# A change to a kernel

A Trainium2 kernel in raw Bass. Each change is traced through the code before it is run; then its result is given, and at the end why.

## The reference

~~~python
import numpy as np
import jax
import jax.numpy as jnp
def _softmax(x, axis=-1):
    return jax.nn.softmax(x, axis=axis)
def _gelu(x):
    return jax.nn.gelu(x, approximate=True)
def _silu(x):
    return jax.nn.silu(x)
def _sigmoid(x):
    return jax.nn.sigmoid(x)
def _layernorm(x, axis=-1, eps=1e-05):
    m = jnp.mean(x, axis=axis, keepdims=True)
    v = jnp.var(x, axis=axis, keepdims=True)
    return (x - m) / jnp.sqrt(v + eps)
def _scatter_add(tgt, idx, src, axis=0):
    return tgt.at[idx].add(src)
def _segment_sum(src, seg, n):
    return jax.ops.segment_sum(src, seg, n)
kernel_name = 'mk_metaformer_d1_conv_nchw384_r2_755444'
def setup_inputs(seed: int=0):
    np.random.seed(seed)
    _w = jnp.asarray
    def _rec_inputs():
        import jax
        import jax.numpy as jnp
        _gk = jax.random.key(seed)
        x = -0.0002221 + 1 * jax.random.normal(jax.random.fold_in(_gk, 1), (16, 192, 32, 32), jnp.float32)
        return x
    x = _rec_inputs()
    def _L0_conv_setup():
        import jax, jax.numpy as jnp
        import numpy as np
        STRIDE = 1
        PAD = 3
        def _dwconv(x, w, stride, pad):
            C = x.shape[1]
            return jax.lax.conv_general_dilated(x, w, window_strides=(stride, stride), padding=[(pad, pad), (pad, pad)], dimension_numbers=('NCHW', 'OIHW', 'NCHW'), feature_group_count=C)
        key = jax.random.key(seed)
        k1, k2 = jax.random.split(key)
        x = jax.random.normal(k1, (16, 192, 32, 32), dtype=jnp.float32)
        k_sz = 7
        fan_out = 1 * k_sz * k_sz
        std = np.sqrt(2.0 / fan_out).astype(np.float32)
        weight = jax.random.normal(k2, (192, 1, k_sz, k_sz), dtype=jnp.float32) * std
        return {'x': x, 'weight': weight}
    _L0_conv_all = _L0_conv_setup()
    _L0_conv_in = {k: v for k, v in _L0_conv_all.items() if k in ('weight',)}
    del _L0_conv_all
    def _L0_ffn_setup():
        import jax, jax.numpy as jnp
        import numpy as np
        NUM_GROUPS = 5
        EPS = 1e-05
        QB = 128.0
        def _binarize_weights_groupwise(W):
            n_out = W.shape[0]
            gs = n_out // NUM_GROUPS
            Wb = jnp.zeros_like(W)
            for g in range(NUM_GROUPS):
                wg = W[g * gs:(g + 1) * gs]
                z = wg - wg.mean()
                ste = z + jax.lax.stop_gradient(jnp.sign(z) - z)
                Wb = Wb.at[g * gs:(g + 1) * gs].set(ste)
            return Wb
        def _quantize_activations_groupwise(x):
            n = x.shape[0]
            gs = n // NUM_GROUPS
            xq = jnp.zeros_like(x)
            for g in range(NUM_GROUPS):
                ag = x[g * gs:(g + 1) * gs]
                gamma = jnp.max(jnp.abs(ag))
                xq = xq.at[g * gs:(g + 1) * gs].set(jnp.clip(ag * QB / (gamma + EPS), -QB + EPS, QB - EPS))
            return xq
        def _bitlinear(x, W, b):
            Wb = _binarize_weights_groupwise(W)
            y = jnp.einsum('btc,oc->bto', x, Wb) + b
            return _quantize_activations_groupwise(y)
        key = jax.random.key(seed)
        k1, k2, k3, k4, k5 = jax.random.split(key, 5)
        B, T, C = (10, 1024, 192)
        H = 4 * C
        lim1 = 1.0 / np.sqrt(C)
        lim2 = 1.0 / np.sqrt(H)
        x = jax.random.normal(k1, (B, T, C), dtype=jnp.float32)
        W1 = jax.random.uniform(k2, (H, C), minval=-lim1, maxval=lim1, dtype=jnp.float32)
        b1 = jax.random.uniform(k3, (H,), minval=-lim1, maxval=lim1, dtype=jnp.float32)
        W2 = jax.random.uniform(k4, (C, H), minval=-lim2, maxval=lim2, dtype=jnp.float32)
        b2 = jax.random.uniform(k5, (C,), minval=-lim2, maxval=lim2, dtype=jnp.float32)
        return {'x': x, 'W1': W1, 'b1': b1, 'W2': W2, 'b2': b2}
    _L0_ffn_all = _L0_ffn_setup()
    _L0_ffn_in = {k: v for k, v in _L0_ffn_all.items() if k in ('W1', 'b1', 'W2', 'b2')}
    del _L0_ffn_all
    return {'x': x, 'L0_conv_weight': _L0_conv_in['weight'], 'L0_ffn_W1': _L0_ffn_in['W1'], 'L0_ffn_b1': _L0_ffn_in['b1'], 'L0_ffn_W2': _L0_ffn_in['W2'], 'L0_ffn_b2': _L0_ffn_in['b2']}
def reference(x, L0_conv_weight, L0_ffn_W1, L0_ffn_b1, L0_ffn_W2, L0_ffn_b2):
    import jax
    import jax.numpy as jnp
    def _L0_conv_ref(x, weight):
        import jax, jax.numpy as jnp
        import numpy as np
        STRIDE = 1
        PAD = 3
        def _dwconv(x, w, stride, pad):
            C = x.shape[1]
            return jax.lax.conv_general_dilated(x, w, window_strides=(stride, stride), padding=[(pad, pad), (pad, pad)], dimension_numbers=('NCHW', 'OIHW', 'NCHW'), feature_group_count=C)
        w_sym = (weight + jnp.rot90(weight, k=1, axes=(2, 3)) + jnp.rot90(weight, k=2, axes=(2, 3)) + jnp.rot90(weight, k=3, axes=(2, 3))) * 0.25
        return _dwconv(x, w_sym, STRIDE, PAD)
    def _L0_ffn_ref(x, W1, b1, W2, b2):
        import jax, jax.numpy as jnp
        import numpy as np
        NUM_GROUPS = 5
        EPS = 1e-05
        QB = 128.0
        def _binarize_weights_groupwise(W):
            n_out = W.shape[0]
            gs = n_out // NUM_GROUPS
            Wb = jnp.zeros_like(W)
            for g in range(NUM_GROUPS):
                wg = W[g * gs:(g + 1) * gs]
                z = wg - wg.mean()
                ste = z + jax.lax.stop_gradient(jnp.sign(z) - z)
                Wb = Wb.at[g * gs:(g + 1) * gs].set(ste)
            return Wb
        def _quantize_activations_groupwise(x):
            n = x.shape[0]
            gs = n // NUM_GROUPS
            xq = jnp.zeros_like(x)
            for g in range(NUM_GROUPS):
                ag = x[g * gs:(g + 1) * gs]
                gamma = jnp.max(jnp.abs(ag))
                xq = xq.at[g * gs:(g + 1) * gs].set(jnp.clip(ag * QB / (gamma + EPS), -QB + EPS, QB - EPS))
            return xq
        def _bitlinear(x, W, b):
            Wb = _binarize_weights_groupwise(W)
            y = jnp.einsum('btc,oc->bto', x, Wb) + b
            return _quantize_activations_groupwise(y)
        h = _bitlinear(x, W1, b1)
        h = jax.nn.gelu(h, approximate=False)
        out = _bitlinear(h, W2, b2)
        return out
    def _gn(v, G=32, eps=1e-05):
        B_, C_, H_, W_ = v.shape
        g = v.reshape(B_, G, C_ // G, H_, W_)
        m = jnp.mean(g, axis=(2, 3, 4), keepdims=True)
        s = jnp.var(g, axis=(2, 3, 4), keepdims=True)
        return ((g - m) / jnp.sqrt(s + eps)).reshape(v.shape)
    def _ln_c(v, eps=1e-06):
        m = jnp.mean(v, axis=1, keepdims=True)
        s = jnp.var(v, axis=1, keepdims=True)
        return (v - m) / jnp.sqrt(s + eps)
    def _ln_t(v, eps=1e-05):
        m = jnp.mean(v, axis=-1, keepdims=True)
        s = jnp.var(v, axis=-1, keepdims=True)
        return (v - m) / jnp.sqrt(s + eps)
    def _to_tokens(v):
        B_, C_, H_, W_ = v.shape
        return v.reshape(B_, C_, H_ * W_).transpose(0, 2, 1)
    def _from_tokens(t, like):
        B_, C_, H_, W_ = like.shape
        return t.transpose(0, 2, 1).reshape(B_, C_, H_, W_)
    x = x + _L0_conv_ref(_ln_c(x), L0_conv_weight)
    t = _to_tokens(x)
    t = t + _L0_ffn_ref(_ln_t(t), L0_ffn_W1, L0_ffn_b1, L0_ffn_W2, L0_ffn_b2)
    x = _from_tokens(t, x)
    return x
_drawn_inputs = setup_inputs
def setup_inputs(seed=0):
    import zlib
    import numpy as np
    out = dict(_drawn_inputs(seed))
    spreads = {}
    factors = {'L0_ffn_b1': 8.0, 'L0_ffn_b2': 8.0}
    for name, (base, spread) in spreads.items():
        noise = np.random.default_rng([zlib.crc32(name.encode()), seed]).standard_normal(out[name].shape)
        drawn = base * np.exp(spread * noise) if base else spread * noise
        out[name] = jnp.asarray(drawn.astype(out[name].dtype))
    for name, factor in factors.items():
        out[name] = (out[name] * factor).astype(out[name].dtype)
    return out
~~~

## The kernel

This version passes the check below. Parts that the changes do not touch are left out, as marked.

~~~python
import concourse.bass as bass
from concourse import mybir
from contextlib import ExitStack
F32 = mybir.dt.float32
F16 = mybir.dt.float16
ALU = mybir.AluOpType
ACT = mybir.ActivationFunctionType
AX = mybir.AxisListType
RMAX = bass.bass_isa.ReduceOp.max
P = 128
B, C, H, W = 16, 192, 32, 32
PIX = H * W
HID = 4 * C
KS, PAD = 7, 3
GROUPS = 5
C1 = C - P
HALF = PIX // 2
QTR = HALF // 2
RB = 4
NB = H // RB
NN = B * NB
PAIRS = B // 2
SG = 16
NSG = C // SG
BLK = NN * SG
CG, CU = 4, 2
NCG, NCU = C // CG, C // CU
UW = 64
WW = 3 * CU * P
# ... lines 30 to 32 left out
MT = HID // P
MH = MT // 2
RP1 = HID // GROUPS // 3
RP2 = C // GROUPS
# ... lines 37 to 56 stand in the diff
    ctx = ExitStack()
    with ctx:
        arena = ctx.enter_context(nc.sbuf_tensor("arena", [P, ARENA], F32))
        def view(at, words, dt=F32):
            v = arena[:, at:at + words]
            return v if dt == F32 else v.bitcast(dt)
        def sb(name, shape, dt=F32):
            return ctx.enter_context(nc.sbuf_tensor(name, shape, dt))
        def sem(name):
            return ctx.enter_context(nc.semaphore(name))
        kz_d = nc.dram_tensor("kz_d", (RB, NCU, 3 * CU * UW * RB), F32).ap()
        park_d = nc.dram_tensor("park_d", (2 * (B - KEPT), P, RB * C), F32).ap()
        X1 = view(0, NN * C).rearrange("p (n c) -> p n c", n=NN)
        XB = NN * C
        XN = view(XB, C * NN).rearrange("p (c n) -> p c n", c=C)
# ... lines 72 to 84 stand in the diff
        w2w = view(at, GROUPS * HID).rearrange("p (g n) -> p g n", g=GROUPS)
        assert at + GROUPS * HID <= XB + 6 * BLK
# ... lines 87 to 115 stand in the diff
        wmean = sb("wmean", [P, 2 * GROUPS])
        am = sb("am", [P, GT])
        am2 = sb("am2", [P, GT])
        gm = sb("gm", [P, 10])
        bank = [ctx.enter_context(nc.psum_tensor(f"bank{i}", [P, 512], F32)) for i in range(8)]
# ... lines 121 to 127 stand in the diff
        tA, tB = bank[4], bank[5]
        xA, xB = bank[6], bank[7]
        consts = sem("consts"); zeroed = sem("zeroed"); ld_k = sem("ld_k"); ker_step = sem("ker_step")
# ... lines 131 to 137 stand in the diff
        conv = sem("conv"); cev = [sem(f"cev{i}") for i in range(2)]
# ... lines 139 to 149 stand in the diff
        st_o = [sem(f"st_o{i}") for i in range(Y2R)]; st_f15 = sem("st_f15")
        block = ctx.enter_context(nc.Block())
        def x1half(h, parked):
            return X1[:, RB * h:RB * h + RB, :] if parked is None or h < 2 * KEPT else parked
        def by_rows(o):
            return o.rearrange("p (r w) -> p w r", r=RB)[:, ::-1, :]
        def yslot(u):
# ... lines 157 to 162 stand in the diff
            return BUFS[:u + 1].count(BUFS[u])
        def user_before(u):
            return max((k for k in range(u) if BUFS[k] == BUFS[u]), default=-1)
        def mean1(k):
            return SM[:, 2 * NB * (k % 3):2 * NB * (k % 3 + 1)]
        def var1(k):
# ... lines 169 to 174 stand in the diff
        def taken(i):
            return batch_of(i) + 1
        @block.sync
        def _(sp):
            sp.dma_start(kraw, cw.rearrange("(p s) o a b -> p (s o) a b", s=2)).then_inc(ld_k, 16)
            def load_x(k):
                t = nat[k % 2]
                sp.dma_start(t[:, 0:2, :], x[2 * k:2 * k + 2, 0:P, :].rearrange("b c n -> c b n")).then_inc(ld_x[k % 2], 16)
                for e in range(2):
# ... lines 184 to 198 stand in the diff
                    dst = WB[BUFS[u]][r * W:(r + 1) * W, d0:d1, :, :].rearrange("p d c m -> p (d c) m")
                    sp.dma_start(dst, src).then_inc(ld_wb[BUFS[u]], 16)
            sp.wait_ge(st_ker, 16 * RB)
            sp.wait_ge(tr1, NB * PAIRS)
            for u in range(NCU):
                if u >= 4:
                    sp.wait_ge(conv, 8 if BUFS[u] >= 4 and user_before(u) < 0 else user_before(u) + 1)
                load_bands(u)
            for e in range(2):
                sp.wait_ge(cev[e], NCG // 2)
# ... lines 209 to 221 stand in the diff
                for e in range(2):
                    at = half * HALF + e * QTR
                    sp.dma_start(out[b, P:C, at:at + QTR], Y2[e * C1:(e + 1) * C1, slot, HALF:OW]).then_inc(done, 16)
# ... lines 225 to 246 stand in the diff
        @block.gpsimd
        def _(pool):
            def diagonal(m):
                pool.affine_select(out=m, in_=m, compare_op=ALU.not_equal, fill=1.0, base=0,
                                   pattern=[[-1, P]], channel_multiplier=1).then_inc(consts, 1)
# ... lines 252 to 260 stand in the diff
            pool.memset(ones, 1.0).then_inc(consts, 1)
            pool.tensor_scalar(perm.rearrange("p (w r) -> p r w", r=RB)[:, :, ::-1],
                               identf[:, :].rearrange("p (r w) -> p r w", r=RB), 1.0, None, ALU.mult).then_inc(consts, 1)
# ... lines 264 to 275 left out
            for s in range(FT + LAGF):
                if 1 <= s <= FT and s % GT == 0:
# ... lines 278 to 283 stand in the diff
                    pool.partition_all_reduce(gm[:, 7:8], gm[:, 6:7], P, RMAX).then_inc(gall2, 1)
        @block.scalar
        def _(act):
            act.dma_start(b1s[:, :], b1.rearrange("(m p) -> p m", p=P), allow_slow_non_contiguous=True).then_inc(ld_b, 16)
            act.dma_start(b2s[:, 0:1], b2[0:P].rearrange("(p o) -> p o", o=1)).then_inc(ld_b, 16)
            for e in range(2):
                act.dma_start(b2s[e * C1:(e + 1) * C1, 1:2], b2[P:C].rearrange("(p o) -> p o", o=1)).then_inc(ld_b, 16)
            act.wait_ge(consts, 4)
            def bring(k):
# ... lines 293 to 300 stand in the diff
                    act.activation(X1[:, n:n + NB + 1:NB, :], bank[t % 8][:, 0:2 * C].rearrange("p (b c) -> p b c", b=2),
                                   ACT.Copy).then_inc(ev_x, 1)
            def deviation(k):
                act.wait_ge(var, k + 1)
                v = var1(k)
# ... lines 306 to 315 stand in the diff
                last.then_inc(xnA, 1)
            for k in range(PAIRS + 2):
                if k < PAIRS:
# ... lines 319 to 323 left out
            def conv_out(g):
                act.wait_ge(conv, 2 * (g + 1))
                dst, src = conv_out_parts(g)
# ... lines 327 to 348 left out
            def deviation2(k):
                a, z = BATCH[k]
                cols = slice(a * NB, z * NB)
                act.wait_ge(var, PAIRS + k + 1)
                act.activation(VR[:, cols], VR[:, cols], ACT.Sqrt, bias=eps[:, 1:2],
                               scale=1.0 / (C * XSC * XSC)).then_inc(sd, 1)
# ... lines 355 to 361 left out
            def hidden(s, m):
                c = s * MT + m
                act.wait_ge(mm1, c + 1)
                if m == 0:
# ... lines 366 to 372 stand in the diff
                               ACT.Identity, bias=b1s[:, m:m + 1], scale=1.0).then_inc(ev1, 1)
            def gelus(u, part):
# ... lines 375 to 380 stand in the diff
                elif u >= Y2R - 2:
                    act.wait_ge(st_f15, 48 * (u - Y2R + 3))
                act.wait_ge(mm2[0], u + 1)
                act.activation(Y2[:, u % Y2R, 0:HALF], m2a[:, :], ACT.Identity, bias=b2s[:, 0:1], scale=1.0).then_inc(ev2, 1)
                act.wait_ge(mm2[1], u + 1)
                act.activation(Y2[:, u % Y2R, HALF:OW], m2b[:, 0:QTR], ACT.Identity, bias=b2s[:, 1:2], scale=1.0).then_inc(ev2, 1)
            for s in range(-2, FT + LAGF):
# ... lines 388 to 394 stand in the diff
                    if 0 <= s < FT:
                        hidden(s, m)
                    if m == 1 and 0 <= s + 1 < FT:
# ... lines 398 to 409 stand in the diff
            dve.wait_ge(ld_k, 16)
            rev = slice(None, None, -1)
# ... lines 412 to 428 left out
            for s in range(2):
                for r in range(RB):
                    for d, (t0, t1) in enumerate(kz_rows(r)):
                        if t1 > t0:
                            a = r + KS - RB * d
# ... lines 434 to 439 stand in the diff
            def merge(kk, st, df, sm, vr):
                dve.wait_ge(bn, have(kk + 1))
                v.tensor_tensor(out=df, in0=st[:, :, 1], in1=st[:, :, 4], op=ALU.subtract).then_inc(mom, 1)
                v.tensor_tensor(out=sm, in0=st[:, :, 1], in1=st[:, :, 4], op=ALU.add).then_inc(mom, 1)
                v.tensor_tensor(out=vr, in0=st[:, :, 2], in1=st[:, :, 5], op=ALU.add).then_inc(mom, 1)
                dve.wait_ge(mom, 4 * kk + 3)
                v.tensor_tensor(out=df, in0=df, in1=df, op=ALU.mult).then_inc(mom, 1)
                dve.wait_ge(mom, 4 * kk + 4)
                v.scalar_tensor_tensor(out=vr, in0=df, scalar=float(C // 4), in1=vr, op0=ALU.mult, op1=ALU.add).then_inc(vsum, 1)
                v.tensor_scalar(sm, sm, -0.5, None, ALU.mult).then_inc(var, 1)
# ... lines 450 to 457 left out
            def normal1(k):
                mul, add = var1(k), mean1(k)
                dve.wait_ge(sd, k + 1)
                v.reciprocal(mul, mul).then_inc(rs, 1)
# ... lines 462 to 473 stand in the diff
                    stats1(k)
# ... lines 475 to 488 left out
            def weight_copies(part):
                dve.wait_ge(prep_t, part + 1)
                n = GROUPS * 3 * RP1
                if part == 0:
                    for dst in (W1A, W1M, W1Q):
                        v.memset(dst[:, n:], 0.0).then_inc(prep_done, 1)
                    for dst, src, ch in ((W1A, t1a, slice(0, P)), (W1Q, t1b, slice(0, P)), (W1M, t1a, slice(0, C1)),
                                         (W1M, t1b, slice(C1, P))):
                        o = dst[ch, 0:n].rearrange("p (g q r) -> p g r q", g=GROUPS, r=3)
                        i = src[ch, :].rearrange("p (g r q) -> p g r q", g=GROUPS, r=3)[:, :, :, 0:RP1]
                        v.tensor_copy(o, i).then_inc(prep_done, 1)
                else:
                    v.memset(W2T[:, :, GROUPS * RP2:], 0.0).then_inc(prep_done, 1)
# ... lines 502 to 525 stand in the diff
                dve.wait_ge(sd, PAIRS + k + 1)
                v.reciprocal(VR[:, cols], VR[:, cols]).then_inc(rs, 1)
                dve.wait_ge(rs, PAIRS + k + 1)
                v.tensor_tensor(out=SM[:, cols], in0=SM[:, cols], in1=VR[:, cols], op=ALU.mult).then_inc(nm, 1)
            def normal(h):
# ... lines 531 to 540 stand in the diff
                last.then_inc(tnv, 1)
            def token_low(h):
                t = TT[:, h % 2, :, :]
                dve.wait_ge(thi, 2 * h + 2)
# ... lines 545 to 550 stand in the diff
                if u % GT == GT - 1:
# ... lines 552 to 572 left out
            def final(u):
# ... lines 574 to 586 left out
                v.scalar_tensor_tensor(out=y[:, 0:HALF], in0=y[:, 0:HALF], scalar=-CLIP, in1=xA[:, :], op0=ALU.max, op1=ALU.add)
                v.scalar_tensor_tensor(out=y[:, HALF:OW], in0=y[:, HALF:OW], scalar=-CLIP, in1=xB[:, 0:QTR],
                                       op0=ALU.max, op1=ALU.add).then_inc(fin, 1)
# ... lines 590 to 610 stand in the diff
                    largest2(s - LAGE)
        @block.tensor
        def _(pe):
            t = nc.tensor
            pe.wait_ge(consts, 2)
            for k in range(PAIRS):
                pe.wait_ge(ld_x[k % 2], 48 * (k // 2 + 1))
                for j in range(NB):
# ... lines 619 to 622 left out
                    cols = slice(j * P, (j + 1) * P)
# ... lines 624 to 631 left out
            def conv_group(g):
                if g >= 4:
                    pe.wait_ge(cev[g % 2], (g - 4) // 2 + 1)
                dst, src = cps[g % 4], X1[:, :, g * CG:(g + 1) * CG]
                t.matmul(dst[:, :].rearrange("p (c n) -> p n c", c=CG), perm, src, start=True, stop=False)
                for c in range(CG):
# ... lines 638 to 644 left out
                    for db in (0, 1, -1):
                        lo, hi = max(0, -db), min(NB, NB - db)
                        last = t.matmul(ps[:, :, lo:hi], WB[BUFS[u]][:, 1 - db, e, :], xn[:, :, lo + db:hi + db],
# ... lines 648 to 650 left out
            for g in range(NCG):
# ... lines 652 to 655 left out
                if g == 43:
                    pe.wait_ge(prep_sign, GROUPS)
                    pe.wait_ge(prep_mean, 2)
                    for q in range(GROUPS):
                        for r in range(3):
                            c = (3 * q + r) * 64
# ... lines 662 to 673 stand in the diff
                    t.transpose(by_rows(xA[:, jj * P:(jj + 1) * P]), x1[:, jj, 0:P], identf[:, :])
                for jj in range(2):
                    t.transpose(by_rows(xB[:, jj * P:(jj + 1) * P]), x1[:, 2 + jj, C1:C], identf[:, :])
                for jj in range(2):
                    last = t.transpose(by_rows(xB[0:C1, jj * P:(jj + 1) * P]), x1[:, jj, P:C], identf[:, :])
                last.then_inc(xps, 1)
            def tokens(h):
# ... lines 681 to 683 left out
                for jj in range(RB):
                    last = t.transpose(by_rows(tA[:, jj * P:(jj + 1) * P]), TN[:, h % 2, jj, 0:P], identf[:, :])
                last.then_inc(trP, 1)
                for jj in range(RB):
                    last = t.transpose(by_rows(tB[:, jj * P:(jj + 1) * P]), TN[:, h % 2, jj, C1:C], identf[:, :])
# ... lines 689 to 699 left out
                t.matmul(o, W1Q[:, fs], TT[:, s % 2, 2, :], start=False, stop=True).then_inc(mm1, 1)
# ... lines 701 to 723 stand in the diff
                        x_back(FT + half, None)
                    continue
                u = s - LAGF
                if 0 <= u < FT:
                    pe.wait_ge(f15, 4)
                    if u:
# ... lines 730 to 739 stand in the diff
                    if 0 <= s < FT:
                        hidden(s, m)
                    if 0 <= u < FT:
# ... lines 743 to 760 left out
~~~

## The check

Each version is built for the chip and then run in the instruction-level simulator with its race detector on. The run must end, and the outputs must be finite and agree with the reference within bounds. A version can fail by a data race, a semaphore race, a deadlock, NaN or inf, wrong values, a read of memory that it has not written, or a refusal by the build. The simulator fills memory that was never written with NaN and refuses most reads of bytes that still belong to an earlier tile. The race detector takes semaphore waits and drains, with what follows from them, as order. Queue order serves between TensorE's matmuls and transposes, except in the row-tile case below; on another engine it does not order a compute instruction's write after an earlier compute instruction's read, whatever the distance. It also counts as data races, when nothing orders them, two engines on one PSUM bank and 32-partition quadrant, reads included; two matmuls from different row tiles of one tiling mode into one bank and quadrant; and two Pool instructions in which different Q7 cores both read or both write the same 16 partitions, the cores being counted from each operand's start partition. A wait on an engine's compute instruction covers its earlier compute instructions. Most reads of SBUF or PSUM bytes last written under another tensor's name are refused, padding included.

## Change 1, to the kernel above

~~~diff
--- before.py
+++ after.py
@@ -37,20 +37,22 @@
 FT = (B // GROUPS * GROUPS) * 2
 GT = FT // GROUPS
 OW = HALF + QTR
-WTN = 3 * HID // 2 + MT * C
+WTN = (3 * HID + MT * C) // 2
 PREP = 14
 ARENA = 52544
-YR, Y2R = 8, 8
+YR, Y2R = 9, 8
 YC = 3
-KEPT = 6
+KEPT = 4
 LAGA = GT
-LAG2 = LAGA + 1
+LAGH = LAGA + 1
+LAG2 = LAGH + 1
 LAGE = LAG2 + 1
 LAGF = LAGE + GT
-VBLK = 3
-BATCH = ((0, 1), (1, 3), (6, 8), (8, 10), (3, 6), (10, 12), (12, 15))
-BSTEP = (-2, -1, 0, 1, 2, 3, 4)
-FREED = {3: 3, 4: 4, 5: 6, 6: 7, 7: 7}
+MH = MT // 2
+VBLK = {k: (0, 1, 2, 3, 8, 9, 10) if k < PAIRS - 2 else tuple(range(9)) for k in range(PAIRS)}
+BATCH = ((0, 2), (2, 6), (6, 10), (10, 12), (12, 15))
+BSTEP = (-2, -1, 0, 1, 2)
+FREED = {3: 2, 4: 3, 5: 3, 6: 4, 7: 5, 8: 5}
 FIRST = 12
 BUFS = [u % 4 if u < FIRST else (4, 5, 0, 1, 2, 3)[(u - FIRST) % 6] for u in range(NCU)]
 def build(nc, x, cw, w1, b1, w2, b2, out):
@@ -72,13 +74,13 @@
         R = XB + C * NN
         PW = 3 * PIX
         nat = [view(at, PW).rearrange("p (s n) -> p s n", s=3) for at in (XB - 2 * NB * C, R)]
-        KZ = view(R - 6144, 6144)[0:C // 2].rearrange("p (r d s u t) -> p r d s u t", r=RB, d=3, s=2, u=UW)
+        KZ = view(5 * 2 * NB * C, 6144)[0:C // 2].rearrange("p (r d s u t) -> p r d s u t", r=RB, d=3, s=2, u=UW)
         wb_at = [R + i * WW for i in range(4)] + [XB, XB + WW]
         WB = [view(at, WW).rearrange("p (d c m) -> p d c m", d=3, c=CU) for at in wb_at]
-        at = XB + BLK
+        at = XB + 2 * WW
         WT = view(at, WTN)
         W1A, W1M, W1Q = [WT[:, i * HID // 2:(i + 1) * HID // 2].bitcast(F16) for i in range(3)]
-        W2T = WT[:, 3 * HID // 2:WTN].rearrange("p (m c) -> p m c", m=MT)
+        W2T = WT[:, 3 * HID // 2:WTN].bitcast(F16).rearrange("p (m c) -> p m c", m=MT)
         at += WTN
         w1w = view(at, GROUPS * 3 * C).rearrange("p (g n) -> p g n", g=GROUPS)
         at += GROUPS * 3 * C
@@ -87,29 +89,35 @@
         w1s = [w1w[:, g, 0:3 * C // 2].bitcast(F16).rearrange("p (r c) -> p r c", r=3) for g in range(GROUPS)]
         w2s = [w2w[:, g, 0:HID // 2].bitcast(F16).rearrange("p (m f) -> p m f", m=MT) for g in range(GROUPS)]
         TT = view(XB, 2 * 3 * HALF // 2, F16).rearrange("p (r k n) -> p r k n", r=2, k=3)
-        assert 3 * HALF <= BLK
-        at = XB + BLK + WTN
+        assert 3 * HALF <= 2 * WW
+        at = XB + 2 * WW + WTN
         TN = view(at, 2 * RB * C).rearrange("p (r j c) -> p r j c", r=2, j=RB)
         at += 2 * RB * C
         Y2 = view(at, Y2R * OW).rearrange("p (r n) -> p r n", r=Y2R)
+        ST2 = view(at, 4 * NB * 6).rearrange("p (n k) -> p n k", n=4 * NB)
+        DF2 = view(at + 4 * NB * 6, 4 * NB)
         at += Y2R * OW
-        X1L = [view(at + i * C * NB, C * NB).rearrange("p (n c) -> p n c", n=NB) for i in range(2)]
-        at += 2 * C * NB
-        X1F = [view(at + i * C * RB, C * RB).rearrange("p (n c) -> p n c", n=RB) for i in range(2)]
+        XL = [view(at + i * C * RB, C * RB).rearrange("p (n c) -> p n c", n=RB) for i in range(3)]
+        at += 3 * C * RB
+        XF = [view(at + i * C * RB, C * RB).rearrange("p (n c) -> p n c", n=RB) for i in range(2)]
         at += 2 * C * RB
+        HI = view(at, MT * HALF, F16).rearrange("p (r m n) -> p r m n", r=2, m=MT)
+        SA = view(at, NN * 6).rearrange("p (n k) -> p n k", n=NN)
+        assert at >= XB + 7 * BLK and at + NN * 6 <= XB + 8 * BLK
+        at += MT * HALF
         YB = at
         at = ARENA - 2 * P - P // 2
         assert YB + YC * MT * HALF <= at and R + PW <= at and R + 4 * WW <= at
         perm, ones, ident = view(at, P), view(at + P, P), view(at + 2 * P, P // 2, F16)
         KK = 2 * KS * KS
-        kraw, kacc = [view(7 * 2 * NB * C - (2 - k) * KK, KK)[0:C // 2].rearrange("p (s a b) -> p s a b", s=2, a=KS)
+        kraw, kacc = [view(5 * 2 * NB * C - (2 - k) * KK, KK)[0:C // 2].rearrange("p (s a b) -> p s a b", s=2, a=KS)
                       for k in range(2)]
         identf = sb("identf", [P, P])
         b1s = sb("b1s", [P, MT])
         b2s = sb("b2s", [P, 2])
         eps = sb("eps", [P, 2])
-        ST = sb("ST", [P, 3 * NB, 6])
-        DF = sb("DF", [P, 3 * NB])
+        ST = sb("ST", [P, 2 * NB, 6])
+        DF = sb("DF", [P, 2 * NB])
         SM = sb("SM", [P, NN])
         VR = sb("VR", [P, NN])
         wsum = sb("wsum", [P, 2 * GROUPS])
@@ -121,7 +129,7 @@
         cps = bank[0:4]
         t1a = bank[4][:, 0:480].bitcast(F16)
         t1b = bank[5][:, 0:480].bitcast(F16)
-        t2 = [bank[6 + m // 3][:, (m % 3) * 96:(m % 3) * 96 + 95].bitcast(F16).rearrange("p (g q) -> p g q", g=GROUPS)
+        t2 = [bank[2 + m // 3][:, (m % 3) * 96:(m % 3) * 96 + 95].bitcast(F16).rearrange("p (g q) -> p g q", g=GROUPS)
               for m in range(MT)]
         m1p = bank[0:2]
         m2a, m2b = bank[2], bank[3]
@@ -131,7 +139,7 @@
         st_ker = sem("st_ker")
         ld_x = [sem(f"ld_x{i}") for i in range(2)]
         tr1 = sem("tr1"); ev_x = sem("ev_x")
-        bn = sem("bn"); mom = sem("mom"); vsum = sem("vsum"); var = sem("var")
+        bn = sem("bn"); mom = sem("mom"); bnA = sem("bnA"); momA = sem("momA"); mix = sem("mix"); vsum = sem("vsum"); var = sem("var")
         sd = sem("sd"); rs = sem("rs"); nm = sem("nm")
         xnA = sem("xnA"); xnV = sem("xnV"); blank = sem("blank")
         ld_wb = [sem(f"ld_wb{i}") for i in range(6)]
@@ -139,11 +147,11 @@
         ld_w = sem("ld_w"); ld_b = sem("ld_b"); bias_step = sem("bias_step")
         prep_sum = sem("prep_sum"); prep_tot = sem("prep_tot"); prep_mean = sem("prep_mean")
         prep_sign = sem("prep_sign"); prep_t = sem("prep_t"); prep_done = sem("prep_done")
-        st_pk = sem("st_pk"); ld_l = [sem(f"ld_l{i}") for i in range(2)]; ld_f = [sem(f"ld_f{i}") for i in range(2)]
+        st_pk = [sem(f"st_pk{k}") for k in range(PAIRS)]; ld_l = [sem(f"ld_l{i}") for i in range(3)]; ld_f = [sem(f"ld_f{i}") for i in range(2)]
         tnv = sem("tnv"); trP = sem("trP"); trQ = sem("trQ"); thi = sem("thi"); tlo = sem("tlo")
         mm1 = sem("mm1"); ev1 = sem("ev1"); amx = sem("amx")
         gmx = sem("gmx"); gall = sem("gall"); gsc_t = sem("gsc_t"); gsc = sem("gsc")
-        gelu = sem("gelu")
+        gelu = sem("gelu"); hiA = sem("hiA"); hiV = sem("hiV"); lo2 = sem("lo2")
         mm2 = [sem("mm2a"), sem("mm2b")]; ev2 = sem("ev2"); amx2 = sem("amx2")
         gmx2 = sem("gmx2"); gall2 = sem("gall2"); gsc2_t = sem("gsc2_t"); gsc2 = sem("gsc2")
         xps = sem("xps"); clipd = sem("clipd"); fin = sem("fin"); f15 = sem("f15")
@@ -157,6 +165,11 @@
             r = u % YR
             at = YB + r * MT * HALF if r < YC else KEPT * NB * C + (r - YC) * MT * HALF
             return view(at, MT * HALF).rearrange("p (g n) -> p g n", n=QTR)
+        def low_half(u, m0, m1):
+            y = yslot(u)[:, 2 * m0:2 * m1, :].bitcast(F16)
+            return y.rearrange("p g (n e) -> p g n e", e=2)[:, :, :, 0]
+        def hib(u, m0, m1):
+            return HI[:, u % 2, m0:m1, :].rearrange("p m (h n) -> p (m h) n", n=QTR)
         def conv_out_parts(g):
             return X1[:, :, g * CG:(g + 1) * CG], cps[g % 4][:, :].rearrange("p (c n) -> p n c", c=CG)
         def uses(u):
@@ -169,6 +182,7 @@
             return VR[:, 2 * NB * (k % 3):2 * NB * (k % 3 + 1)]
         def kz_rows(r):
             return [(max(0, r + 1 - RB * d), min(RB, r + 1 + KS - RB * d)) for d in range(3)]
+        KZ_USED = [(1 if r == RB - 1 else 0, 2 if r == 0 else 3) for r in range(RB)]
         KER_STEPS = 7 + 2 * sum(z > a for r in range(RB) for a, z in kz_rows(r)) + 1
         def batch_of(i):
             return next(k for k, (a, z) in enumerate(BATCH) if a <= i < z)
@@ -184,15 +198,17 @@
                     sp.dma_start(t[e * C1:(e + 1) * C1, 2, :], x[2 * k + e, P:C, :]).then_inc(ld_x[k % 2], 16)
             load_x(0)
             load_x(1)
-            sp.wait_ge(ker_step, KER_STEPS)
-            for r in range(RB):
-                sp.dma_start(kz_d[r], KZ[:, r, :, :, :, :].rearrange("p d s u t -> p (d s u t)")).then_inc(st_ker, 16)
             for k in range(2, PAIRS):
                 sp.wait_ge(tr1, NB * (k - 1))
                 load_x(k)
+                if k == 3:
+                    sp.wait_ge(ker_step, KER_STEPS)
+                    for r, (d0, d1) in enumerate(KZ_USED):
+                        sp.dma_start(kz_d[r, :, d0 * CU * UW * RB:d1 * CU * UW * RB],
+                                     KZ[:, r, d0:d1, :, :, :].rearrange("p d s u t -> p (d s u t)")).then_inc(st_ker, 16)
             def load_bands(u):
                 for r in range(RB):
-                    d0, d1 = (1 if r == RB - 1 else 0), (2 if r == 0 else 3)
+                    d0, d1 = KZ_USED[r]
                     win = CU * UW * RB
                     src = bass.AP(kz_d.tensor, ((r * NCU + u) * 3 + d0) * win,
                                   [[RB, W], [UW * RB, CU * (d1 - d0)], [1, P]])
@@ -209,13 +225,11 @@
             for k in range(KEPT // 2, PAIRS):
                 a = 4 * (k - KEPT // 2)
                 sp.dma_start(park_d[a:a + 4].rearrange("h p m -> p h m"), X1[:, 2 * NB * k:2 * NB * (k + 1), :]
-                             .rearrange("p (h n) c -> p h (n c)", h=4)).then_inc(st_pk, 16)
-            def bring(i):
-                h = 2 * (i - KEPT)
-                sp.dma_start(X1L[i % 2].rearrange("p (h n) c -> p h (n c)", h=2),
-                             park_d[h:h + 2].rearrange("h p m -> p h m")).then_inc(ld_l[i % 2], 16)
-            def bring_half(h):
-                sp.dma_start(X1F[h % 2].rearrange("p n c -> p (n c)"), park_d[h - 2 * KEPT]).then_inc(ld_f[h % 2], 16)
+                             .rearrange("p (h n) c -> p h (n c)", h=4)).then_inc(st_pk[k], 16)
+            def bring_on(h):
+                sp.dma_start(XL[h % 3].rearrange("p n c -> p (n c)"), park_d[h - 2 * KEPT]).then_inc(ld_l[h % 3], 16)
+            def bring_back(h):
+                sp.dma_start(XF[h % 2].rearrange("p n c -> p (n c)"), park_d[h - 2 * KEPT]).then_inc(ld_f[h % 2], 16)
             def store(u, slot, done):
                 b, half = u // 2, u % 2
                 sp.dma_start(out[b, 0:P, half * HALF:(half + 1) * HALF], Y2[:, slot, 0:HALF]).then_inc(done, 16)
@@ -225,22 +239,24 @@
             for h in range(2):
                 sp.wait_ge(f15, 2 * (h + 1))
                 store(FT + h, Y2R - 2 + h, st_f15)
-            sp.wait_ge(st_pk, 16 * (PAIRS - KEPT // 2))
-            bring(KEPT)
-            bring(KEPT + 1)
-            bring_half(2 * KEPT)
-            bring_half(2 * KEPT + 1)
+            sp.wait_ge(st_pk[KEPT // 2], 16)
+            for h in range(2 * KEPT, 2 * KEPT + 3):
+                bring_on(h)
+            bring_back(2 * KEPT)
+            bring_back(2 * KEPT + 1)
+            for k in range(KEPT // 2 + 1, PAIRS):
+                sp.wait_ge(st_pk[k], 16)
             for s in range(FT + LAGF + 2):
-                i = KEPT + 2 + (s - 2 * KEPT) // 2
-                if s >= 2 * KEPT and s % 2 == 0 and i < B - 1:
-                    sp.wait_ge(tnv, 2 * (i - 2) + 2)
-                    bring(i)
+                h = s + 1
+                if 2 * KEPT + 3 <= h < FT:
+                    sp.wait_ge(tnv, h - 2)
+                    bring_on(h)
                 u = s - LAGF - 1
                 if 0 <= u < FT:
                     sp.wait_ge(fin, u + 1)
                     store(u, u % Y2R, st_o[u % Y2R])
                     if 2 * KEPT <= u < FT - 2:
-                        bring_half(u + 2)
+                        bring_back(u + 2)
             for r in range(Y2R):
                 sp.wait_ge(st_o[r], 48 * len(range(r, FT, Y2R)))
             sp.wait_ge(st_f15, 96)
@@ -252,9 +268,9 @@
             pool.memset(identf[:, :], 0.0).then_inc(consts, 1)
             pool.wait_ge(consts, 1)
             diagonal(identf[:, :])
-            pool.memset(view(R - 6144, 6144), 0.0).then_inc(zeroed, 1)
             pool.memset(eps[:, 0:1], 1e-6).then_inc(consts, 1)
             pool.memset(eps[:, 1:2], 1e-5 / (XSC * XSC)).then_inc(consts, 1)
+            pool.memset(view(5 * 2 * NB * C, 6144), 0.0).then_inc(zeroed, 1)
             pool.memset(ident, 0.0).then_inc(consts, 1)
             pool.wait_ge(consts, 5)
             diagonal(ident)
@@ -278,6 +294,12 @@
                     g = s // GT - 1
                     pool.wait_ge(gmx, g + 1)
                     pool.partition_all_reduce(gm[:, 1:2], gm[:, 0:1], P, RMAX).then_inc(gall, 1)
+                u = s - LAGH
+                if 0 <= u < FT:
+                    for e, done in enumerate((hiA, hiV)):
+                        pool.wait_ge(done, u + 1)
+                        pool.tensor_tensor(out=low_half(u, e * MH, (e + 1) * MH), in0=yslot(u)[:, e * MT:(e + 1) * MT, :],
+                                           in1=hib(u, e * MH, (e + 1) * MH), op=ALU.subtract).then_inc(lo2, 1)
                 u = s - LAGE
                 if 0 <= u < FT and u % GT == GT - 1:
                     pool.wait_ge(gmx2, u // GT + 1)
@@ -293,8 +315,10 @@
                 for j in range(NB):
                     t = NB * k + j
                     act.wait_ge(tr1, t + 1)
-                    if t == NB * (PAIRS - 2):
+                    if t == NB * 4:
                         act.wait_ge(ker_step, KER_STEPS)
+                    if t == NB * 5:
+                        act.wait_ge(st_ker, 16 * RB)
                     if t == NB * (PAIRS - 1):
                         act.wait_ge(tr1, NB * (PAIRS - 1))
                     n = 2 * NB * k + j
@@ -306,10 +330,8 @@
                 act.activation(v, v, ACT.Sqrt, bias=eps[:, 0:1], scale=1.0 / C).then_inc(sd, 1)
             def normal1(k):
                 act.wait_ge(nm, k + 1)
-                if k == 0:
-                    act.wait_ge(st_ker, 16 * RB)
                 for n in range(2 * NB):
-                    if n % NB >= VBLK:
+                    if n not in VBLK[k]:
                         b = 2 * NB * k + n
                         last = act.activation(XN[:, :, b], X1[:, b, :], ACT.Identity, bias=mean1(k)[:, n:n + 1],
                                               scale=var1(k)[:, n:n + 1])
@@ -366,7 +388,7 @@
                     if s >= YR:
                         act.wait_ge(mm2[1], s - YR + 1)
                     elif s >= YC:
-                        act.wait_ge(st_pk, 16 * (PAIRS - KEPT // 2))
+                        act.wait_ge(st_pk[KEPT // 2 + s - YC], 16)
                         act.wait_ge(f15, 4)
                         act.wait_ge(var, PAIRS + FREED[s])
                 act.activation(yslot(s)[:, 2 * m:2 * m + 2, :], m1p[c % 2][:, :].rearrange("p (h n) -> p h n", h=2),
@@ -375,6 +397,11 @@
                 act.wait_ge(gsc, u // GT + 1)
                 y = yslot(u)[:, 4 * part:4 * part + 4, :]
                 act.activation(y, y, ACT.Gelu, scale=gm[:, 5:6]).then_inc(gelu, 1)
+            def high(u):
+                act.wait_ge(gelu, 3 * (u + 1))
+                if u >= 2:
+                    act.wait_ge(mm2[1], u - 1)
+                act.activation(hib(u, 0, MH), yslot(u)[:, 0:MT, :], ACT.Copy).then_inc(hiA, 1)
             def result(u):
                 if u >= Y2R:
                     act.wait_ge(st_o[u % Y2R], 48 * (u // Y2R))
@@ -388,7 +415,11 @@
                 if s == -2:
                     x_alone(0)
                     x_alone(1)
+                if s == -2:
+                    deviation2(0)
                 u, first = s - LAGA, (s - LAGA) % GT == 0
+                if 0 <= s - LAGH < FT:
+                    high(s - LAGH)
                 if 0 <= s - LAGE < FT:
                     result(s - LAGE)
                 for m in range(MT):
@@ -398,12 +429,12 @@
                         token_high(s + 1)
                     if m % 2 and 0 <= u < FT and not first:
                         gelus(u, m // 2)
+                    for k in range(1, len(BATCH)):
+                        if BSTEP[k] + 1 == s and m == 3:
+                            deviation2(k)
                 if 0 <= u < FT and first:
                     for part in range(3):
                         gelus(u, part)
-                for k in range(len(BATCH)):
-                    if BSTEP[k] == s:
-                        deviation2(k)
         @block.vector
         def _(dve):
             v = nc.vector
@@ -434,6 +465,7 @@
                             rows = kacc[:, s, a - t1 + 1:a - t0 + 1, :].rearrange("p a b -> p b a")
                             v.tensor_copy(KZ[:, r, d, s, W - 1 - PAD:W + PAD, t0:t1], rows[:, :, rev]).then_inc(ker_step, 1)
             v.memset(wsum[:, :], 0.0).then_inc(ker_step, 1)
+            MIX = 15
             def have(kk):
                 k = max(0, kk - PAIRS)
                 return min(kk, PAIRS) * 2 * NB + sum(q - p for p, q in BATCH[:k]) * NB
@@ -462,12 +494,9 @@
                 dve.wait_ge(rs, k + 1)
                 v.tensor_tensor(out=add, in0=add, in1=mul, op=ALU.mult).then_inc(nm, 1)
                 dve.wait_ge(nm, k + 1)
-                if k == 0:
-                    dve.wait_ge(st_ker, 16 * RB)
-                for n in range(2 * NB):
-                    if n % NB < VBLK:
-                        b = 2 * NB * k + n
-                        last = v.tensor_scalar(XN[:, :, b], X1[:, b, :], mul[:, n:n + 1], add[:, n:n + 1], ALU.mult, ALU.add)
+                for n in VBLK[k]:
+                    b = 2 * NB * k + n
+                    last = v.tensor_scalar(XN[:, :, b], X1[:, b, :], mul[:, n:n + 1], add[:, n:n + 1], ALU.mult, ALU.add)
                 last.then_inc(xnV, 1)
             for k in range(PAIRS + 1):
                 if k < PAIRS:
@@ -502,24 +531,63 @@
                     for m in range(MT):
                         v.tensor_copy(W2T[:, m, 0:GROUPS * RP2].rearrange("p (g q) -> p g q", g=GROUPS),
                                       t2[m]).then_inc(prep_done, 1)
+            def lower_statistics(a, z):
+                for n in range(a, z):
+                    v.bn_stats(SA[:, n, :], X1[:, n, 0:P]).then_inc(bnA, 1)
+            per = NN // 8
             for g in range(NCG):
                 if g % 2:
                     dve.wait_ge(conv, 2 * (g + 1))
                     dst, src = conv_out_parts(g)
                     v.tensor_copy(dst, src).then_inc(cev[1], 1)
+                if g == 32:
+                    for e in range(2):
+                        dve.wait_ge(cev[e], P // CG // 2)
+                if 32 <= g < 48 and g % 2:
+                    lower_statistics((g - 32) // 2 * per, ((g - 32) // 2 + 1) * per)
                 if g == 33:
                     weight_sums()
                 if g == 37:
                     weight_means()
                 if g == 45:
                     weight_copies(0)
-            weight_copies(1)
             def statistics(k):
                 a, z = BATCH[k]
                 for n in range(a * NB, z * NB):
-                    v.bn_stats(ST[:, n - a * NB, :], X1[:, n, :]).then_inc(bn, 1)
-                cols, m = slice(a * NB, z * NB), (z - a) * NB
-                merge(PAIRS + k, ST[:, 0:m, :], DF[:, 0:m], SM[:, cols], VR[:, cols])
+                    v.bn_stats(ST2[:, n - a * NB, :], X1[:, n, P:C]).then_inc(bn, 1)
+                n0, n1, m = a * NB, z * NB, (z - a) * NB
+                sa, sb_, sm, vr, df = SA[:, n0:n1, :], ST2[:, 0:m, :], SM[:, n0:n1], VR[:, n0:n1], DF2[:, 0:m]
+                at = MIX * k
+                if k == 0:
+                    dve.wait_ge(bnA, NN)
+                dve.wait_ge(bn, have(PAIRS + k + 1))
+                v.tensor_tensor(out=sa[:, :, 0], in0=sa[:, :, 1], in1=sa[:, :, 4], op=ALU.add).then_inc(mix, 1)
+                v.tensor_tensor(out=sb_[:, :, 0], in0=sb_[:, :, 1], in1=sb_[:, :, 4], op=ALU.add).then_inc(mix, 1)
+                v.tensor_tensor(out=sa[:, :, 3], in0=sa[:, :, 1], in1=sa[:, :, 4], op=ALU.subtract).then_inc(mix, 1)
+                v.tensor_tensor(out=sb_[:, :, 3], in0=sb_[:, :, 1], in1=sb_[:, :, 4], op=ALU.subtract).then_inc(mix, 1)
+                v.tensor_tensor(out=vr, in0=sa[:, :, 2], in1=sa[:, :, 5], op=ALU.add).then_inc(mix, 1)
+                v.tensor_tensor(out=df, in0=sb_[:, :, 2], in1=sb_[:, :, 5], op=ALU.add).then_inc(mix, 1)
+                dve.wait_ge(mix, at + 4)
+                v.tensor_tensor(out=sa[:, :, 3], in0=sa[:, :, 3], in1=sa[:, :, 3], op=ALU.mult).then_inc(mix, 1)
+                v.tensor_tensor(out=sb_[:, :, 3], in0=sb_[:, :, 3], in1=sb_[:, :, 3], op=ALU.mult).then_inc(mix, 1)
+                v.tensor_tensor(out=sa[:, :, 1], in0=sa[:, :, 0], in1=sb_[:, :, 0], op=ALU.subtract).then_inc(mix, 1)
+                v.scalar_tensor_tensor(out=sm, in0=sa[:, :, 0], scalar=2.0, in1=sb_[:, :, 0], op0=ALU.mult,
+                                       op1=ALU.add).then_inc(mix, 1)
+                dve.wait_ge(mix, at + 7)
+                v.scalar_tensor_tensor(out=vr, in0=sa[:, :, 3], scalar=float(P // 4), in1=vr, op0=ALU.mult,
+                                       op1=ALU.add).then_inc(mix, 1)
+                dve.wait_ge(mix, at + 8)
+                v.scalar_tensor_tensor(out=df, in0=sb_[:, :, 3], scalar=float(C1 // 4), in1=df, op0=ALU.mult,
+                                       op1=ALU.add).then_inc(mix, 1)
+                dve.wait_ge(mix, at + 9)
+                v.tensor_tensor(out=sa[:, :, 1], in0=sa[:, :, 1], in1=sa[:, :, 1], op=ALU.mult).then_inc(mix, 1)
+                dve.wait_ge(mix, at + 10)
+                v.tensor_scalar(sm, sm, -1.0 / 6.0, None, ALU.mult).then_inc(mix, 1)
+                dve.wait_ge(mix, at + 12)
+                v.tensor_tensor(out=vr, in0=vr, in1=df, op=ALU.add).then_inc(mix, 1)
+                dve.wait_ge(mix, at + 15)
+                v.scalar_tensor_tensor(out=vr, in0=sa[:, :, 1], scalar=P * C1 / (4 * C), in1=vr, op0=ALU.mult,
+                                       op1=ALU.add).then_inc(var, 1)
             def scales(k):
                 a, z = BATCH[k]
                 cols = slice(a * NB, z * NB)
@@ -531,10 +599,10 @@
                 i, half = h // 2, h % 2
                 dve.wait_ge(nm, PAIRS + taken(i))
                 if i >= KEPT:
-                    dve.wait_ge(ld_l[i % 2], 16 * ((i - KEPT) // 2 + 1))
+                    dve.wait_ge(ld_l[h % 3], 16 * ((h - 2 * KEPT) // 3 + 1))
                 if h >= 2:
                     dve.wait_ge(trQ, h - 1)
-                x1 = x1half(h, X1L[i % 2][:, half * RB:(half + 1) * RB, :])
+                x1 = x1half(h, XL[h % 3])
                 for jj in range(RB):
                     n = RB * h + jj
                     last = v.tensor_scalar(TN[:, h % 2, jj, :], x1[:, jj, :], VR[:, n:n + 1], SM[:, n:n + 1], ALU.mult, ALU.add)
@@ -545,6 +613,11 @@
                 v.tensor_tensor(out=t[:, 2, :], in0=tB[:, :], in1=t[:, 1, :], op=ALU.subtract).then_inc(tlo, 1)
                 dve.wait_ge(tlo, 2 * h + 1)
                 v.tensor_tensor(out=t[0:C1, 1, :], in0=tA[0:C1, :], in1=t[0:C1, 0, :], op=ALU.subtract).then_inc(tlo, 1)
+            def high(u):
+                dve.wait_ge(gelu, 3 * (u + 1))
+                if u >= 2:
+                    dve.wait_ge(mm2[1], u - 1)
+                v.tensor_copy(hib(u, MH, MT), yslot(u)[:, MT:2 * MT, :]).then_inc(hiV, 1)
             def largest(u):
                 dve.wait_ge(ev1, MT * (u + 1))
                 v.tensor_reduce(am[:, u % GT:u % GT + 1], yslot(u), AX.XY, ALU.max, apply_absolute_value=True).then_inc(amx, 1)
@@ -590,21 +663,25 @@
             for e in range(2):
                 dve.wait_ge(cev[e], NCG // 2)
             for s in range(-2, FT + LAGF):
+                for k in range(1, len(BATCH)):
+                    if BSTEP[k] + 2 == s:
+                        scales(k)
+                if 0 <= s + 1 < FT:
+                    token_low(s + 1)
+                if 0 <= s - LAGH < FT:
+                    high(s - LAGH)
+                if s >= -1 and s + 2 < FT:
+                    normal(s + 2)
                 if 1 <= s <= FT:
                     largest(s - 1)
-                if 0 <= s + 1 < FT:
-                    token_low(s + 1)
-                for k in range(len(BATCH)):
-                    if BSTEP[k] + 1 == s and k:
-                        scales(k)
-                if s >= -1 and s + 2 < FT:
-                    normal(s + 2)
                 for k in range(len(BATCH)):
                     if BSTEP[k] == s:
                         statistics(k)
                 if s == -2:
                     scales(0)
                     normal(0)
+                if s == -1:
+                    weight_copies(1)
                 if 0 <= s - LAGF < FT:
                     final(s - LAGF)
                 if 0 <= s - LAGE < FT:
@@ -662,12 +739,6 @@
                             t.transpose(t1a[:, c:c + RP1], w1s[q][0:RP1, r, 0:P], ident[0:RP1, 0:RP1])
                             last = t.transpose(t1b[:, c:c + RP1], w1s[q][0:RP1, r, C1:C], ident[0:RP1, 0:RP1])
                     last.then_inc(prep_t, 1)
-                if g == 45:
-                    pe.wait_ge(prep_sign, 2 * GROUPS)
-                    for m in range(MT):
-                        for q in range(GROUPS):
-                            last = t.transpose(t2[m][:, q, :], w2s[q][0:RP2, m, :], ident[0:RP2, 0:RP2])
-                    last.then_inc(prep_t, 1)
             def x_back(h, parked):
                 x1 = x1half(h, parked)
                 for jj in range(RB):
@@ -701,23 +772,29 @@
             def lower(u, m):
                 if m == 0 and u >= 1:
                     pe.wait_ge(ev2, 2 * u)
-                if m % 2 == 0:
-                    pe.wait_ge(gelu, 3 * u + m // 2 + 1)
-                last = t.matmul(m2a[:, :], W2T[:, m, 0:P], yslot(u)[:, 2 * m:2 * m + 2, :].rearrange("p e n -> p (e n)"),
-                                start=(m == 0), stop=(m == MT - 1))
+                if m % MH == 0:
+                    pe.wait_ge(lo2, 2 * u + m // MH + 1)
+                o = m2a[:, :].rearrange("p (h n) -> p h n", h=2)
+                for n, src in enumerate((hib(u, m, m + 1), low_half(u, m, m + 1))):
+                    last = t.matmul(o, W2T[:, m, 0:P], src, start=(m == n == 0), stop=(m == MT - 1 and n == 1))
                 if m == MT - 1:
                     last.then_inc(mm2[0], 1)
             def upper(u):
                 for m in range(MT):
-                    for e in range(2):
-                        last = t.matmul(m2b[e * C1:(e + 1) * C1, 0:QTR], W2T[:, m, P:C], yslot(u)[:, 2 * m + e, :],
-                                        start=(m == 0), stop=(m == MT - 1))
+                    for n, src in enumerate((hib(u, m, m + 1), low_half(u, m, m + 1))):
+                        for e in range(2):
+                            last = t.matmul(m2b[e * C1:(e + 1) * C1, 0:QTR], W2T[:, m, P:C], src[:, e, :],
+                                            start=(m == n == 0), stop=(m == MT - 1 and n == 1))
                 last.then_inc(mm2[1], 1)
             for e in range(2):
                 pe.wait_ge(cev[e], NCG // 2)
-            pe.wait_ge(prep_done, PREP)
             for s in range(-2, FT + LAGF):
                 if s == -2:
+                    pe.wait_ge(prep_sign, 2 * GROUPS)
+                    for m in range(MT):
+                        for q in range(GROUPS):
+                            last = t.transpose(t2[m][:, q, :], w2s[q][0:RP2, m, :], ident[0:RP2, 0:RP2])
+                    last.then_inc(prep_t, 1)
                     for half in range(2):
                         if half:
                             pe.wait_ge(f15, 2)
@@ -730,10 +807,11 @@
                         pe.wait_ge(fin, u)
                     if u >= 2 * KEPT:
                         pe.wait_ge(ld_f[u % 2], 16 * ((u - 2 * KEPT) // 2 + 1))
-                    x_back(u, X1F[u % 2])
+                    x_back(u, XF[u % 2])
                 if 0 <= s + 1 < FT:
                     tokens(s + 1)
                 if s == 0:
+                    pe.wait_ge(prep_done, PREP)
                     pe.wait_ge(bias_step, 1)
                 u = s - LAG2
                 for m in range(MT):
~~~

### Trace

1. Hunks, in order.
 - Constants: WTN 1728 words, YR 9, KEPT 4, LAGH 7, LAG2 8, LAGE 9, LAGF 15; new VBLK, BATCH, BSTEP, FREED.
 - Arena: KZ moves into X1, kraw and kacc move within it; W2T becomes F16; new ST2, DF2, XL, XF, HI, SA.
 - `t2` moves to banks 2 and 3. New semaphores mix, bnA, hiA, hiV, lo2, and st_pk per pair.
 - Helpers `low_half`, `hib`, `KZ_USED`.
 - SP: kernel store after load_x(3), partial; parking, bring_on, bring_back.
 - Pool: memset moved; subtraction for the low halves.
 - ACT: waits in bring, VBLK split, hidden's waits, `high`, deviation2 timing.
 - DVE: lower_statistics, new statistics, `high`, loop reordered, weight_copies(1) at s=-1.
 - PE: W2 transposes at s=-2, prep_done wait at s=0, hi and lo matmuls.

2. Arena, in words from XB=24576. WB4/5 and TT take 0..1536, WT ..3264, w1w ..6144, w2w ..9984 (assert 12288). After the weights: TN 3264..4800, Y2 ..10944, XL ..13248, XF ..14784, HI ..17856, with SA at 14784..15552 (asserts 14336 and 16384 hold). YB=42432, plus 9216 is 51648, at most 52224. Slots 3..8 start at 6144 and end at 24576 = XB exactly. All fits, and ST shrinks.

3. KZ spans 15360..21504, X1 pairs 5 and 6; kraw/kacc sit at the end of pair 4; nat[0] is pair 7. The evacuation at t=32 waits `ker_step`, at t=40 waits `st_ker, 16 * RB`, at t=56 waits tr1 56. Could SP stall? The store follows load_x(3), which needs tr1 16; ACT needs st_ker only at t=40. DVE builds the kernel before its pair loop. No cycle. XN no longer holds KZ, so the removed k==0 waits protected nothing that remains there.

4. Partial kernel store: r=0 writes d 0..1, r=3 writes d 1..2, others all three. load_bands reads the same `KZ_USED`; an access reaches at most 124+127=251 inside each 256-element window. No unwritten DRAM is read. Four stores still give 64. The moved Pool memset keeps five consts increments ahead of `wait_ge(consts, 5)`.

5. VBLK: DVE takes 7 of 16 blocks for pairs 0..5 and 9 for pairs 6 and 7; ACT takes the complement. Each block has one writer.

6. lower_statistics: at g=32 DVE waits both cev at 16, so channels 0..127 are evacuated. SA covers XN channels 115..121, whose convolution reads are done. per=16 at g=33,35,..,47 gives 128 blocks, matching `bnA, NN`. ACT's cev[0]=16 needs only DVE evacuations up to g=25, already issued. No deadlock.

7. statistics: the mix increments number 15, equal to MIX. Waits at 4, 7, 8, 9, 10, 12, 15 precede the matching readers; op 9 overwrites sa1 after the wait at 4 covered its readers. Does the next batch overwrite ST2 while it is read? The wait at `at + 15` covers every ST2 and DF2 read. A batch has at most 4*8=32 entries, the ST2 size. Algebra: mean (2*sa0+sb0)/6; between-term 128*64/192/4 of the squared difference. Both right.

8. ST2 sits at 4800..5024 inside old w1w; PE finished reading w1s before prep_t 1, which weight_copies(0) awaited. TN is covered likewise. Y2 slot 6 starts at 9408 and overlaps w2s[4] (9216..9600). Does x_alone write too early? PE issues the W2 transposes before x_back, and xps covers them, as the Trainium skill's TensorE page gives in-order MATMUL completion. x_alone's body is left out; xps comes from the x_back it evacuates.

9. t2 in banks 2 and 3: both cev at 24 precede the transposes. DVE reads at s=-1; PE's next write there is lower(0) at s=8, after prep_done 14 (7+7 increments) at s=0. tokens(0) now writes banks 4 and 5 before that wait. Could t1a still be read? The wait lines 681..683 are left out, but its TN input comes from DVE normal(0), after weight_copies(0), through tnv. Closed subject to that consumption wait.

10. Scales timing: batch 0 is computed at s=-2. For k=1: statistics s=-1, deviation2 s=0 m=3, scales s=1; normal(4) needs it at s=2. Batch (12,15): statistics s=2, scales s=4. ACT at s=0 first needs hidden(0), hence DVE's s=-1 weight copies and token_low(0); these need only ACT s=-1. No cycle.

11. Slots: slot 3 overwrites batches 4,5 after st_pk[2] and var 8+2 (batches to 5). Slot 4 needs three (to 9), slot 6 four (to 11), slot 8 five plus f15 4 for batch 15. normal and x_back read X1 only for h<8. At s=9, hidden waits mm2[1]≥1, upper(0), issued at PE s=8. Right.

12. Parking: 24 entries. Pair 2 gives h=8..11, covering bring_on 8,9,10 and bring_back 8,9. h=11 reuses XL[2] after tnv 9, which is normal(8); its ld_l wait is 32. At the last, h=29, tnv 27 is normal(26). XF reuse follows fin. SP's wait for fin lags DVE by a step, so normal is supplied in time.

13. Split of y: ACT writes HI chunks m 0..2 and DVE 3..5, each after gelu 3(u+1); HI's u%2 slot waits mm2[1]≥u-1. Is SA dead by s=7? ACT waited var for batch 4; DVE waited sd after it. Pool waits hiA or hiV before overwriting the low 16 bits of each f32 word, element by element in place. `hib` and `low_half` are both [128,6,256] and all in SBUF, legal for Pool; both instructions start at partition 0, so each core keeps its partitions.

14. lower(u): lo2≥2u+1 at m=0, 2u+2 at m=3; Pool's e halves cover exactly m 0..2 and 3..5. F16 operands on both sides, N=512, one bank. start is at m=n=0 and stop at m=5,n=1; in upper the two e groups lie in different quadrant pairs, so the clears do not meet. hi plus lo keeps about 22 bits and the ±1 weights are exact in F16.

15. Steady cycle at s: ACT high(s-7) needs gelus from s-1; Pool follows in s; PE lower uses it at s+1. result(s-9) needs PE s-1, and lower's ev2 needs ACT's start of s. DVE token_low now precedes largest; does it lose cover for TT reuse? thi comes from ACT after hidden(s,0), whose mm1≥6s+1 covers hidden(s-1). At s=12, largest(11) gives gsc for gelus(6), and high(6) waits only at s=13. normal(s+2) waits trQ s+1, PE step s-1. No cycle.

16. Forecast: no fault found. Riskiest is Pool's in-place half-word overwrite of yslot, closed by `pool.wait_ge(done, u + 1)` and PE's lo2 wait; the 3-D bitcast in `low_half` and left-out waits in tokens leave some doubt. The version should pass.

Verdict before the run: it passes the check (chance of passing: 82 in 100).

### Result

The version passed the check. It also gave the right result on a Trainium2 chip.

## Why change 1 passed

A near version produced NaN or inf:

~~~text
NonfiniteError: bank6 has 365 nan elements, 1.5008223684210527%
~~~

From that version to this one:

~~~diff
--- before.py
+++ after.py
@@ -130,5 +130,5 @@
         t1a = bank[4][:, 0:480].bitcast(F16)
         t1b = bank[5][:, 0:480].bitcast(F16)
-        t2 = [bank[6 + m // 3][:, (m % 3) * 96:(m % 3) * 96 + 95].bitcast(F16).rearrange("p (g q) -> p g q", g=GROUPS)
+        t2 = [bank[2 + m // 3][:, (m % 3) * 96:(m % 3) * 96 + 95].bitcast(F16).rearrange("p (g q) -> p g q", g=GROUPS)
               for m in range(MT)]
         m1p = bank[0:2]
@@ -740,10 +740,4 @@
                             last = t.transpose(t1b[:, c:c + RP1], w1s[q][0:RP1, r, C1:C], ident[0:RP1, 0:RP1])
                     last.then_inc(prep_t, 1)
-                if g == 45:
-                    pe.wait_ge(prep_sign, 2 * GROUPS)
-                    for m in range(MT):
-                        for q in range(GROUPS):
-                            last = t.transpose(t2[m][:, q, :], w2s[q][0:RP2, m, :], ident[0:RP2, 0:RP2])
-                    last.then_inc(prep_t, 1)
             def x_back(h, parked):
                 x1 = x1half(h, parked)
@@ -797,4 +791,9 @@
             for s in range(-2, FT + LAGF):
                 if s == -2:
+                    pe.wait_ge(prep_sign, 2 * GROUPS)
+                    for m in range(MT):
+                        for q in range(GROUPS):
+                            last = t.transpose(t2[m][:, q, :], w2s[q][0:RP2, m, :], ident[0:RP2, 0:RP2])
+                    last.then_inc(prep_t, 1)
                     for half in range(2):
                         if half:
~~~

The place that could most easily break is the life of `t2`. `weight_copies(1)` now runs at s=-1, after `token_low(0)`; the W2 transposes must keep their PSUM bytes until then.

In the near version `t2` lay in banks 6 and 7, which are also `xA, xB = bank[6], bank[7]`. PE filled it at g=45, then `x_back(FT + half, None)` at s=-2 overwrote all of bank 6 and the first 256 columns of bank 7 with fp32 values. `token_low(0)` waits `thi`, which rests on `tokens(0)`, issued after `x_back`, so the copy reads the overwritten banks. The message fits: 365 elements at 1.5008% make 24320 = 128 × 190, one `t2[m]` seen as F16. Low halves of fp32 words have an all-ones F16 exponent about once in 32, and they are half the elements. The copy is likely the reader; the message names only bank6.

Here `t2` is `bank[2 + m // 3]`. The transposes follow PE's two waits `pe.wait_ge(cev[e], NCG // 2)`, so the convolution has left banks 2 and 3. The next PE writer there, `lower(0)` at s=8, comes after `pe.wait_ge(prep_done, PREP)` at s=0. The rule comes from the code: PSUM bytes must not be rewritten before their last reader finishes.

The trace in hindsight. The forecast was right. Step 9 decided it: the `cev` waits before the transposes, and `prep_done` 14 (7+7, recounted) before `lower(0)` at s=8. It did not say that banks 6 and 7 would have been overwritten by `x_back`.

Step 8 is false in "ST2 sits at 4800..5024": `ST2` is 4*8*6 = 192 words, 4800..4992, and `DF2` takes 4992..5024. Step 11 is false in "normal and x_back read X1 only for h<8": `x_back(FT + half, None)` also reads X1 for h=30 and 31.

Step 8 on `x_alone` and step 9 on lines 681..683 rested on left-out code. The pass settles in the simulator the doubts over the `low_half` bitcast and the token waits; the stated chip run gave the right result too.

To carry over. When a PSUM evacuation is moved later, list every writer of its banks between the fill and the new read, and check that the new banks are free at the fill and stay unwritten until the read is waited for.
